# A change to a kernel

A Trainium2 kernel in raw Bass. Each change is traced through the code before it is run; then its result is given, and at the end why.

## The inputs

From the reference program:

~~~python
kernel_name = 'mk_gnn_ffn_d4_gnn_r8_32a928'
~~~

The reference program's inputs, by name, type and shape:

~~~text
x: float32 [256, 768]
src: int32 [4096]
dst: int32 [4096]
edge_type_3: int32 [4096]
L0_gnn_query_embs: float32 [8, 64, 768]
L0_gnn_W_rel1: float32 [3, 768, 768]
L0_gnn_W_root1: float32 [768, 768]
L0_gnn_b1: float32 [768]
L0_gnn_W_rel2: float32 [3, 768, 768]
L0_gnn_W_root2: float32 [768, 768]
L0_gnn_b2: float32 [768]
L0_gnn_Wg: float32 [768, 1536]
L0_gnn_bg: float32 [768]
L0_gnn_Wq: float32 [768, 1536]
L0_gnn_bq: float32 [768]
L0_ffn_g1: float32 [768]
L0_ffn_b1: float32 [768]
L0_ffn_g2: float32 [768]
L0_ffn_b2: float32 [768]
L0_ffn_Wr: float32 [768]
L0_ffn_br: float32 []
L0_ffn_Wq: float32 [768, 768]
L0_ffn_bq: float32 [768]
L0_ffn_Wk: float32 [768, 768]
L0_ffn_bk: float32 [768]
L0_ffn_Wv: float32 [768, 768]
L0_ffn_bv: float32 [768]
L0_ffn_Wo: float32 [768, 768]
L0_ffn_bo: float32 [768]
L0_ffn_Wm: float32 [768, 768]
L0_ffn_bm: float32 [768]
L0_ffn_W1: float32 [768, 384]
L0_ffn_bf1: float32 [384]
L0_ffn_W2: float32 [384, 768]
L0_ffn_bf2: float32 [768]
L1_gnn_W1: float32 [768, 1024]
L1_gnn_a_src1: float32 [4, 256]
L1_gnn_a_dst1: float32 [4, 256]
L1_gnn_b1: float32 [1024]
L1_gnn_g1: float32 [1024]
L1_gnn_be1: float32 [1024]
L1_gnn_Wr1: float32 [768, 1024]
L1_gnn_br1: float32 [1024]
L1_gnn_W2: float32 [1024, 768]
L1_gnn_a_src2: float32 [1, 768]
L1_gnn_a_dst2: float32 [1, 768]
L1_gnn_b2: float32 [768]
L1_gnn_g2: float32 [768]
L1_gnn_be2: float32 [768]
L1_gnn_Wr2: float32 [1024, 768]
L1_gnn_br2: float32 [768]
L1_ffn_Wr: float32 [8, 768]
L1_ffn_Wi: float32 [8, 384, 768]
L1_ffn_bi: float32 [8, 384]
L1_ffn_Wo: float32 [8, 768, 384]
L1_ffn_bo: float32 [8, 768]
L2_gnn_W1: float32 [1024, 768]
L2_gnn_att_src1: float32 [8, 128]
L2_gnn_att_dst1: float32 [8, 128]
L2_gnn_b1: float32 [1024]
L2_gnn_W2: float32 [768, 1024]
L2_gnn_att_src2: float32 [1, 768]
L2_gnn_att_dst2: float32 [1, 768]
L2_gnn_b2: float32 [768]
L2_ffn_gate_w: float32 [8, 768]
L2_ffn_gate_b: float32 [8]
L2_ffn_W1: float32 [8, 768, 768]
L2_ffn_B1: float32 [8, 768]
L2_ffn_W3: float32 [8, 768, 768]
L2_ffn_B3: float32 [8, 768]
L2_ffn_W2: float32 [8, 384, 768]
L2_ffn_B2: float32 [8, 768]
L2_ffn_Ws1: float32 [768, 768]
L2_ffn_Bs1: float32 [768]
L2_ffn_Ws3: float32 [768, 768]
L2_ffn_Bs3: float32 [768]
L2_ffn_Ws2: float32 [384, 768]
L2_ffn_Bs2: float32 [768]
L3_gnn_W: float32 [64, 64]
L3_gnn_attn_l: float32 [1, 12, 64]
L3_gnn_attn_r: float32 [1, 12, 64]
L3_gnn_W_res: float32 [64, 64]
L3_ffn_W_qkv: float32 [2304, 768]
L3_ffn_b_qkv: float32 [2304]
L3_ffn_W_gate: float32 [8, 768]
L3_ffn_b_gate: float32 [8]
L3_ffn_A: float32 [8, 16, 768]
L3_ffn_B_lora: float32 [8, 2304, 16]
L3_ffn_W_proj: float32 [768, 768]
L3_ffn_b_proj: float32 [768]
~~~

## The kernel

This version passes the check below. Parts that the changes do not touch are left out, as marked.

~~~python
from contextlib import ExitStack
import concourse.bass as bass
from concourse import mybir
P = 128
F32 = mybir.dt.float32
BF16 = mybir.dt.bfloat16
FR = mybir.dt.float32r
I32 = mybir.dt.int32
I16 = mybir.dt.int16
ALU = mybir.AluOpType
ACT = mybir.ActivationFunctionType
AX = mybir.AxisListType
N = 256
D = 768
# ... lines 15 to 22 left out
WARM = (7, 8, 8, 8, 8)
# ... lines 24 to 44 left out
def _plan():
    def rgcn(n):
        return [[("root" + n, "Wroot" + n, None, 6, "V")] + [("rel" + n + str(r), "Wrel" + n, r, 6, "V") for r in range(3)],
                [("gh" + n, "Wgh", None, 6, "V")],
# ... lines 49 to 62 stand in the diff
            main.append(("f2c" + str(e - 1), "f2W2", e - 1, 3, "V"))
        main.append(("f2b" + str(e), *(("f2W3", e) if e < 8 else ("f2Ws3", None)), 6, "V"))
    main.append(("f2c7", "f2W2", 7, 3, "V"))
    main.append(("f2c8", "f2Ws2", None, 3, "V"))
# ... lines 67 to 73 left out
        for label, name, index, n, low in part:
# ... lines 75 to 86 left out
TILES, UNITS, FIRST, CLOSER = _plan()
class Sem:
    def __init__(self, handle, step=1):
        self.handle, self.step, self.count, self.point = handle, step, 0, {}
# ... lines 91 to 93 left out
    def also(self, *name):
        if name:
            assert self.point.get(name, self.count) == self.count, name
            self.point[name] = self.count
        return self.handle, self.step
# ... lines 99 to 109 left out
    def wait_ge(self, sem, *name):
        assert name or sem is self.own
        if isinstance(self.e, Tally):
            return
        value = sem.point[name] if name else sem.count
        if value > self.seen.get(id(sem), 0):
            self.e.wait_ge(sem.handle, value)
            self.seen[id(sem)] = value
def build(nc, dr, out, qgr):
    ctx = ExitStack()
    with ctx:
# ... lines 121 to 131 left out
        X = sb("X", 1536)
        XN = sb("XN", 1536)
# ... lines 134 to 142 left out
        with nc.sbuf_tensor("pad", [P, 8192], F32), nc.sbuf_tensor("AS", [P, 3072], FR) as AS, \
                nc.sbuf_tensor("XS", [P, 3072], FR) as XS, nc.sbuf_tensor("GS", [P, 3072], FR) as GS:
# ... lines 145 to 150 left out
        pe, act, vec, pool = newsem("pe_done"), newsem("act_done"), newsem("vec_done"), newsem("pool_done")
# ... lines 152 to 154 left out
        x_in, cols_in, edges_in, query_in, lora_in, stored = (newsem(n, 16) for n in (
# ... lines 156 to 161 left out
        T, A, V, G, L = Port(pe), Port(act), Port(vec), Port(pool), Port()
        x3 = X[:, :].rearrange("p (m f) -> p m f", m=2)
        xn3 = XN[:, :].rearrange("p (m f) -> p m f", m=2)
        XT = XTt[:, :].rearrange("p (k n) -> p k n", k=KT)
        AhT = AhTt[:, :].rearrange("p (r k n) -> p r k n", r=3, k=2)
        L3, L13 = (t[:, :].rearrange("p (m s) -> p m s", m=2) for t in (LOGS, LOGS1))
        ASv, XSv, GSv = (v[:, :].rearrange("p (a k n) -> p a k n", a=2, k=6) for v in (AS, XS, GS))
        HSv = HS[:, :].rearrange("p (a k n) -> p a k n", a=2, k=8)
        GH = [GS[:, 1536 * i:1536 * (i + 1)].rearrange("p (a k n) -> p a k n", a=2, k=3) for i in range(2)]
        def col(name, i=0, n=None):
            a, w = COLS[name]
            return cp[:, a + i:a + i + (w - i if n is None else n)]
# ... lines 174 to 177 left out
        def sm(name, n):
            if name not in smalls:
                at = sum(k for _, k in smalls.values())
                assert at + n <= 2560
                smalls[name] = (at, n)
            at, k = smalls[name]
            assert k == n, name
            return SM[:, at:at + n]
        def sm2(name, n):
            return sm(name, 2 * n).rearrange("p (m e) -> p m e", m=2)
# ... lines 188 to 200 left out
        def bank_at(i, name, *free):
            for sem, *point in held.get(i, ()):
                T.wait_ge(sem, *point)
            held[i] = free
            bank_of[name] = i
            return banks[i]
# ... lines 207 to 209 left out
        def ps(*name):
            return banks[bank_of[name]]
# ... lines 212 to 214 left out
        def w_hi(i, n=1):
            return WH[:, TILES[i].pair * TILE:(TILES[i].pair + n) * TILE]
        def w_lo(i, n=1):
            return WL[:, TILES[i].pair * TILE:(TILES[i].pair + n) * TILE]
        def low(i):
            return lo if TILES[i].low == "V" else log
        def ahead(i):
            return min(TILES[i].end, i + NPAIR)
        def feed_act(upto):
            for i in range(A.fed, upto):
                t = TILES[i]
                A.wait_ge(landed[t.unit % NRAW], t.unit)
                if t.owner is not None:
                    A.wait_ge(pe, "w", t.owner)
                A.e.activation(w_hi(i), w_raw(i), ACT.Copy).then_inc(*hi("w", i))
            A.fed = max(A.fed, upto)
        def feed_vec(upto):
            for i in range(V.fed, upto):
                if TILES[i].low == "V":
                    V.wait_ge(hi, "w", i)
                    V.e.tensor_tensor(w_lo(i), w_raw(i), w_hi(i), ALU.subtract).then_inc(*lo("w", i))
            V.fed = max(V.fed, upto)
        def feed_pool(upto):
            for i in range(G.fed, upto):
                if TILES[i].low == "G":
                    G.wait_ge(hi, "w", i)
                    G.e.tensor_tensor(w_lo(i), w_raw(i), w_hi(i), ALU.subtract).then_inc(*log("w", i))
            G.fed = max(G.fed, upto)
        def load_units(upto):
            for u in range(L.fed, len(UNITS)):
# ... lines 245 to 247 left out
                src = dr[name] if index is None else dr[name][index]
# ... lines 249 to 259 left out
        def load_row(name, width, free=None, parts=None):
# ... lines 261 to 272 left out
        def three_N(wh, wl, x):
            return [(x[0], wh), (x[0], wl), (x[1], wh)]
        def mm(o, pairs, first=True, last=True, lint=False):
            n = len(pairs)
            for i, (l, r) in enumerate(pairs):
                ins = T.e.matmul(o, l, r, start=i == 0 and first, stop=i == n - 1 and last, skip_group_check=lint)
            return ins
        def tr(o, i):
            n = i.shape[0]
            return T.e.transpose(o, i, ident[0:n, 0:n])
        def xs_at(k):
            return XSv[:, 0, k, :], XSv[:, 1, k, :]
        def gs_at(k):
            return GSv[:, 0, k, :], GSv[:, 1, k, :]
        def gh_at(i):
            return lambda k: (GH[i][:, 0, k, :], GH[i][:, 1, k, :])
        def pe_gemm_T(name, t0, f0, f1, xs, free, before=None, more=None, at_=None):
            for f in range(f0, f1):
                b = bank((name, f), free(f)) if at_ is None else bank_at(at_[f % len(at_)], (name, f), free(f))
                T.wait_ge(low(t0 + f), "w", t0 + f)
                wh, wl = w_hi(t0 + f), w_lo(t0 + f)
# ... lines 294 to 302 left out
        def pe_gemm_N(name, t0, kt, nn, xs, free, before=None, more=None, wide=512, c0=0):
            i = t0
            hold = {}
            for c in range(c0, c0 + nn, 256):
                n = 2 if kt == 6 else 1
                h = c % wide
                for m in range(2):
                    if h == 0:
                        hold[m] = bank((name, c, m), free(c, m))
                    T.wait_ge(low(i + n - 1), "w", i + n - 1)
                    o = hold[m][:, h:h + 256]
                    ms = slice(m * P, (m + 1) * P)
                    for k in range(kt):
                        if before is not None and c == 0 and m == 0:
                            before(k)
                        if kt == 6:
                            wh, wl = (v.rearrange("p (t k c) -> p t k c", t=2, k=6)[:, :, k, :]
                                      for v in (w_hi(i, 2), w_lo(i, 2)))
                        else:
                            wh, wl = (v.rearrange("p (k c) -> p k c", k=kt)[:, k, :] for v in (w_hi(i), w_lo(i)))
                        x = xs(k)
                        ins = mm(o, three_N(wh, wl, (x[0][:, ms], x[1][:, ms])), k == 0, k == kt - 1 and more is None)
                    if more is not None:
                        ins = mm(o, more(m, c, c + 256), False, True)
                    ins.then_inc(*pe(name, c, m))
                for j in range(i, i + n):
                    pe.also("w", j)
                i += n
        def pe_lin8(name, t0, us, free, before, at_, between=None):
            for u in us:
                bs = [bank_at(at_[u][m], (name, u, m), free(u, m)) for m in range(2)]
                for k in range(8):
# ... lines 335 to 337 left out
                    T.wait_ge(low(i), "w", i)
                    if u == us[0]:
                        before(k)
                    wh, wl = w_hi(i)[:, j * 256:(j + 1) * 256], w_lo(i)[:, j * 256:(j + 1) * 256]
                    for m in range(2):
                        ms = slice(m * P, (m + 1) * P)
                        ins = mm(bs[m][:, 0:256], three_N(wh, wl, (HSv[:, 0, k, ms], HSv[:, 1, k, ms])), k == 0, k == 7)
                        if k == 7:
                            ins.then_inc(*pe(name, u, m))
                            if m and j == 2:
# ... lines 348 to 353 stand in the diff
            else:
                bs = [bank_at(at_[j], (name, 2 * j), *free(2 * j)) for j in range(kt // 2)]
            for m in range(2):
                before(m)
                for k in range(kt):
                    h = (k % 2) * 256
                    ins = tr(bs[k // 2][:, h + m * P:h + (m + 1) * P], src[:, m, k * P:(k + 1) * P])
                    if m and k % 2:
                        ins.then_inc(*pe(name, k - 1))
        def warm(name, n):
            b = bank(("warm", name), (pe, "warm", name))
            T.wait_ge(cols_in, "cols")
            for _ in range(n):
                ins = T.e.matmul(b[:, 0:256], ident, iota[:, 0:256], start=True, stop=True)
            ins.then_inc(*pe("warm", name))
        def two(b):
            return b[:, :].rearrange("p (k n) -> p k n", k=2)
        def fetch(name, f):
            A.wait_ge(vec, "tiny")
            A.e.activation(sm("fetch" + name, 1), sm("tiny", 1), f).then_inc(*act())
# ... lines 374 to 377 left out
        def act_upper(h, src, *name):
            A.e.activation(h, src, ACT.Copy).then_inc(*act("upper", *name))
        def vec_lower(l, src, h, *name):
            V.wait_ge(act, "upper", *name)
            V.e.tensor_tensor(l, src, h, ALU.subtract).then_inc(*vec("lower", *name))
        def act_gemm(t0, n, evac=None, f0=0):
# ... lines 384 to 388 left out
        def vec_gemm(t0, n, evac=None, f0=0):
# ... lines 390 to 394 left out
        def act_gemm_N(name, t0, kt, nn, evac=None):
            for j, c in enumerate(range(0, nn, 256)):
                feed_act(ahead(t0 + j * (2 if kt == 6 else 1)))
                if evac is not None and (c % 512 or c + 256 >= nn):
                    for m in range(2):
                        evac(name, m, c - c % 512, c + 256)
        def vec_gemm_N(name, t0, kt, nn, evac):
            for j, c in enumerate(range(0, nn, 256)):
                feed_vec(ahead(t0 + j * (2 if kt == 6 else 1)))
                if c % 512 or c + 256 >= nn:
                    for m in range(2):
                        evac(name, m, c - c % 512, c + 256)
        def part(name, c0, c1, m):
            return bank_of[name, c0, m], (name, c1 - 256, m)
        def n_out(name, c0, c1, m):
            return banks[bank_of[name, c0, m]][:, 0:c1 - c0]
        def vec_stats(name, src, F, before):
            half = F // 2
            for m in range(2):
                before(m)
                for c in range(2):
                    V.e.bn_stats(sm((name, "st", m), 12)[:, 6 * c:6 * c + 6],
                                 src[:, m, c * half:(c + 1) * half]).then_inc(*vec())
        def xstat(name, m, c0, c1):
            V.wait_ge(vec)
            for c in range(c0 // 256, c1 // 256):
                V.e.bn_stats(sm((name, "st", m), 18)[:, 6 * c:6 * c + 6], x3[:, m, 256 * c:256 * (c + 1)]).then_inc(*vec())
        def vec_moments(name, n):
            ag, rs = sm2((name, "ag"), 2), sm((name, "rs"), 2)
            V.wait_ge(vec)
            for m in range(2):
                V.e.bn_aggr(ag[:, m, :], sm((name, "st", m), n)).then_inc(*vec(name, "moments", m))
            V.wait_ge(act, name, "sqrt")
            V.e.reciprocal(rs, rs).then_inc(*vec())
            V.wait_ge(vec)
        def act_sqrt(name, then=None):
            fetch(name, ACT.Sqrt)
            A.wait_ge(vec, name, "moments", 1)
            A.wait_ge(cols_in, "cols")
            A.e.activation(sm((name, "rs"), 2), sm2((name, "ag"), 2)[:, :, 1], ACT.Sqrt,
                           bias=col("eps")).then_inc(*act(name, "sqrt"))
            if then is not None:
                fetch(name + "then", then)
        def vec_norm(name, src, dst, F):
            ag, rs = sm2((name, "ag"), 2), sm((name, "rs"), 2)
            for m in range(2):
                V.e.tensor_scalar(dst[:, m, 0:F], src[:, m, 0:F], ag[:, m, 0:1], rs[:, m:m + 1],
                                  ALU.subtract, ALU.mult).then_inc(*vec(name, m))
        def vec_ln(name, src, dst, F, stats=None):
            if stats is not None:
# ... lines 445 to 450 stand in the diff
        dcode = wk(16832, a=32)
        NB = 10
        oh = [wk(at, a=512).bitcast(BF16) for at in (*range(3072, 6144, 512), *range(14592, 16640, 512))]
# ... lines 454 to 463 left out
        def adj_sync():
# ... lines 465 to 469 left out
            L.e.dma_start(x3, dr["x"].rearrange("(m p) f -> p m f", p=P)).then_inc(*x_in("x"))
            L.e.dma_start(XN[:, 0:1024], dr["pick"]).then_inc(*pick_in("pick"))
            L.e.dma_start(cp[:, :], dr["cols"]).then_inc(*cols_in("cols"))
# ... lines 473 to 481 left out
        def adj_pe():
# ... lines 483 to 496 left out
            def queries(c, i0):
# ... lines 498 to 500 left out
                wh, wl = (v.rearrange("p (t k c) -> p t k c", t=2, k=6) for v in (w_hi(i, 2), w_lo(i, 2)))
                for k in range(6):
                    T.wait_ge(vec, "lower", "q", k)
                    for m in range(4):
                        ms = slice(m * P, (m + 1) * P)
# ... lines 506 to 634 left out
        def rgcn_pe(n):
# ... lines 636 to 644 left out
            def products(t0, bs, first, last, at, before):
                for f in range(6):
                    o = bs[f // 2][:, (f % 2) * 256:(f % 2) * 256 + 256]
                    T.wait_ge(low(t0 + f), "w", t0 + f)
                    wh, wl = w_hi(t0 + f), w_lo(t0 + f)
# ... lines 650 to 675 left out
        def rgcn_act(n):
            t0 = FIRST["root" + n]
            def x_in_(k):
                src = XT if n == "1" else hT
# ... lines 680 to 689 left out
                act_upper(pair_of(AG_IN[r], 0, f), two(ps("ag" + n, r, f)), "ag" + n, r, f)
# ... lines 691 to 708 left out
            for f in range(6):
# ... lines 710 to 715 left out
                A.e.activation(hT[:, f, :], ps("hid" + n, f // 2)[:, (f % 2) * 256:(f % 2) * 256 + 256], ACT.Relu,
                               bias=col("g0b" + n, f, 1)).then_inc(*act("hid" + n, f))
# ... lines 718 to 720 left out
        def rgcn_vec(n):
            t0 = FIRST["root" + n]
            def x_in_(k):
                src = XT if n == "1" else hT
                vec_lower(pair_of(XSv, 1, k), src[:, k:k + 2, :], pair_of(XSv, 0, k), "x" + n, k)
            def aggregate(r, f):
                vec_lower(pair_of(AG_IN[r], 1, f), two(ps("ag" + n, r, f)), pair_of(AG_IN[r], 0, f), "ag" + n, r, f)
# ... lines 728 to 748 left out
        def gate_sync(n):
            last, nxt = FIRST["gh" + n], FIRST["root2" if n == "1" else "f0q"]
            def before(b):
                return (n, b - 2) if b >= 2 else ("1", b + 6) if n == "2" else None
# ... lines 753 to 1195 left out
        fq, fk, fv, fom, fw1 = (FIRST["f0" + n] for n in ("q", "k", "v", "om", "w1"))
# ... lines 1197 to 1203 left out
        def l0ffn_pe():
# ... lines 1205 to 1242 left out
            for c in range(0, 768, 256):
# ... lines 1244 to 1246 left out
                for part_ in range(2):
# ... lines 1248 to 1250 left out
                    wh, wl = (v.rearrange("p (t k c) -> p t k c", t=2, k=6) for v in (w_hi(i, 2), w_lo(i, 2)))
                    for m in range(2):
                        o = ob[m][:, h:h + 256]
                        ms = slice(m * P, (m + 1) * P)
# ... lines 1255 to 1260 left out
                        if part_ == 0:
                            T.wait_ge(*row_sem("f0bom"))
                            T.wait_ge(vec, "mT")
                            ins = mm(o, [(mT[0:2, ms], row("f0bom")[0:2, c:c + 256])], False, False, True)
                        ins.then_inc(*pe("om", c, part_, m))
                    for j in (i, i + 1):
                        pe.also("w", j)
                    i += 2
            warm("f0c", WARM[2])
# ... lines 1270 to 1277 stand in the diff
                if after is not None:
                    A.wait_ge(*after)
                for i in range(2):
                    A.e.activation(nT[:, k + i, :], two(ps(name, k))[:, i, :], ACT.Identity, bias=col(be, k + i, 1),
                                   scale=col(g, k + i, 1)).then_inc(*act())
                act.also(name, k)
# ... lines 1284 to 1289 left out
        def affine_vec(name, g, be, after=None):
# ... lines 1291 to 1293 left out
            for i in range(2):
                V.e.tensor_scalar(nT[:, 2 + i, :], two(ps(name, 2))[:, i, :], col(g, 2 + i, 1), col(be, 2 + i, 1),
                                  ALU.mult, ALU.add).then_inc(*vec())
# ... lines 1297 to 1299 left out
        def l0ffn_act():
# ... lines 1301 to 1303 left out
            A.wait_ge(vec, "f0a", "moments", 1)
            A.wait_ge(vec, "tiny")
            A.e.activation(sm(("f0b", "rs"), 2), sm2(("f0a", "ag"), 2)[:, :, 1], ACT.Sqrt,
                           bias=sm("eps2", 1), scale=1.00001).then_inc(*act("f0b", "sqrt"))
            A.e.activation(sm(("f0a", "rs"), 2), sm2(("f0a", "ag"), 2)[:, :, 1], ACT.Sqrt,
                           bias=col("eps")).then_inc(*act("f0a", "sqrt"))
# ... lines 1310 to 1312 left out
            A.e.activation(srow, ps("z0")[:, 0:256], ACT.Sigmoid, bias=col("f0br")).then_inc(*act("srow"))
            A.wait_ge(vec, "f0bq8")
            act_gemm(fq, 6, lambda f: A.e.activation(f0qA[:, f, :], ps("f0q", f)[:, 0:256], ACT.Identity,
                                                     bias=sm("f0bq8", 6)[:, f:f + 1], scale=-0.125).then_inc(*act("f0q", f)))
            act_gemm(fk, 6, lambda f: A.e.activation(f0kA[:, f, :], ps("f0k", f)[:, 0:256], ACT.Identity,
                                                     bias=col("f0bk", f, 1)).then_inc(*act("f0k", f)))
# ... lines 1319 to 1323 left out
            def beside(i):
                if i == 2:
                    A.wait_ge(pool, "mix")
                    act_upper(GSv[:, 0, :, :], mixT, "mix")
            pair_act(att0, beside)
            for c in range(0, 12, 2):
                feed_act(ahead(fom + c))
            act_sqrt("f0c", ACT.Gelu)
            affine_act("nT1", "f0g2", "f0b2", (pe, "om", 512, 1, 1))
            def gelu(k):
                A.e.activation(gtmp[:, k, :], ps("f0u", k)[:, 0:256], ACT.Gelu, bias=col("f0bf1", k, 1)).then_inc(*act("gelu", "f0", k))
# ... lines 1335 to 1341 stand in the diff
            V.wait_ge(vec)
            for m in range(2):
                V.e.bn_aggr(ag[:, m, :], sm(("f0a", "st", m), 18)).then_inc(*vec("f0a", "moments", m))
            V.wait_ge(act, "f0b", "sqrt")
            V.e.reciprocal(twice, twice).then_inc(*vec())
            V.wait_ge(vec)
            for m in range(2):
                V.e.tensor_scalar(HN[:, m, :], x3[:, m, :], ag[:, m, 0:1], twice[:, m:m + 1],
                                  ALU.subtract, ALU.mult).then_inc(*vec("f0b", m))
            V.wait_ge(act, "f0a", "sqrt")
            V.e.reciprocal(once, once).then_inc(*vec())
            V.wait_ge(vec)
            affine_vec("nT0", "f0g1", "f0b1")
            for m in range(2):
                V.e.tensor_scalar(xn3[:, m, :], x3[:, m, :], ag[:, m, 0:1], once[:, m:m + 1],
                                  ALU.subtract, ALU.mult).then_inc(*vec("f0a", m))
            V.wait_ge(cols_in, "cols")
            V.e.tensor_scalar(sm("f0bq8", 6), col("f0bq"), -0.125, None, ALU.mult).then_inc(*vec("f0bq8"))
# ... lines 1360 to 1368 left out
            V.e.reciprocal(ssum, ssum).then_inc(*vec())
# ... lines 1370 to 1377 left out
            V.e.tensor_scalar(pooled, pooled, ssum, None, ALU.mult).then_inc(*vec("pooled"))
# ... lines 1379 to 1398 left out
            for k in range(6):
                V.wait_ge(vec, "pooled")
                V.e.scalar_tensor_tensor(out=mixT[:, k, :], in0=srow, scalar=pooled[:, k:k + 1], in1=nT[:, k, :],
                                         op0=ALU.mult, op1=ALU.add).then_inc(*vec("mixT", k))
# ... lines 1403 to 1420 left out
            for c in range(0, 768, 256):
                feed_vec(ahead(fom + c // 256 * 4))
                feed_vec(ahead(fom + c // 256 * 4 + 2))
                if c:
                    c0 = c - c % 512
                    for m in range(2):
                        V.wait_ge(pe, "om", c, 1, m)
                        V.wait_ge(pool, "lower", "mix")
                        V.e.tensor_tensor(hx[:, m, c0:c + 256], ps("om", c0, m)[:, 0:c + 256 - c0], xn3[:, m, c0:c + 256],
                                          ALU.add).then_inc(*vec("hx", c0, m))
            vec_ln("f0c", hx, xn3, D, lambda m: V.wait_ge(vec, "hx", 512, m))
            affine_vec("nT1", "f0g2", "f0b2", (pe, "om", 512, 1, 1))
            for k in range(3):
                feed_vec(ahead(fw1 + k))
                vec_lower(GH[0][:, 1, k, :], gtmp[:, k, :], GH[0][:, 0, k, :], "gelu", "f0", k)
            V.wait_ge(*row_sem("f0bf2"))
# ... lines 1437 to 1449 stand in the diff
            G.wait_ge(vec, "mrow")
            G.e.tensor_tensor(mixT, mixT, mrow.unsqueeze(1).broadcast_to((P, 6, 256)), ALU.mult).then_inc(*pool("mix"))
            G.wait_ge(act, "upper", "mix")
            G.e.tensor_tensor(GSv[:, 1, :, :], mixT, GSv[:, 0, :, :], ALU.subtract).then_inc(*pool("lower", "mix"))
# ... lines 1454 to 1554 left out
        def gat_vec(g, evac, at=nothing):
# ... lines 1556 to 1597 left out
        def xl_dots(g, name, m, c, rows_, count):
            V.wait_ge(pe, name, c, m)
            for h in range(c // g.C, (c + 256) // g.C):
                dots(g, ps(name, c, m)[:, h * g.C - c:(h + 1) * g.C - c], m, h, rows_, count)
            vec.also(name + "dots", c, m)
# ... lines 1603 to 1674 left out
        def xs_pe(name):
            pe_to_T(name + "T", xn3, KT, lambda m: T.wait_ge(vec, name, m), lambda k: [(vec, "lower", name, k)])
        def xs_act(name):
            for k in range(0, 6, 2):
                A.wait_ge(pe, name + "T", k)
                act_upper(pair_of(XSv, 0, k), two(ps(name + "T", k)), name, k)
        def xs_vec(name):
            for k in range(0, 6, 2):
                V.wait_ge(pe, name + "T", k)
                vec_lower(pair_of(XSv, 1, k), two(ps(name + "T", k)), pair_of(XSv, 0, k), name, k)
        def xt_pool(name):
            for k in range(0, 6, 2):
                G.wait_ge(vec, "lower", name, k)
                G.e.tensor_tensor(XT[:, k:k + 2, :], pair_of(XSv, 0, k), pair_of(XSv, 1, k), ALU.add).then_inc(*pool(name + "T", k))
        w1, wr1, w2, wr2 = (FIRST["g1" + n] for n in ("W1", "Wr1", "W2", "Wr2"))
        g1xl = wk(0, m=2, f=1024)
# ... lines 1691 to 1707 left out
            load_row("g1ad2", 768, (vec, "g1a_rows"))
            load_units(wr2 + 8)
            load_row("g1b2", 768, (vec, "g1a_o", 1, 2))
            load_row("g1g2", 768, (vec, "g1b_rows"))
# ... lines 1712 to 1722 stand in the diff
                if i in (-1, 0, 2, 4):
                    skip(*{-1: (0, 1), 0: (1, 3), 2: (3, 4), 4: (4, 5)}[i])
            gat_pe(gat1, lambda o, h: as_rows(gat1, o, h), lambda: T.wait_ge(act, "g1xl", 768, 1), at)
            skip(5, 7)
# ... lines 1727 to 1749 left out
        def xl_act(name, t0, xl):
            feed_act(ahead(t0))
            for c in range(0, 768, 256):
                feed_act(ahead(t0 + c // 128 + 2))
                xl_out(name, xl, c)
        def xl_out(name, xl, c):
            for m in range(2):
                A.wait_ge(vec, name + "dots", c, m)
                act_copy(xl[:, m, c:c + 256], ps(name, c, m)[:, 0:256], name, c, m)
# ... lines 1759 to 1768 stand in the diff
            vec.also(g.name + "dots")
        def xm_act(name, t0, xl):
            for u in range(3):
                lin8_feed(feed_act, t0, [u])
                if u < 2:
                    xm_out(name, xl, u)
        def xm_out(name, xl, u):
            for m in range(2):
# ... lines 1777 to 1784 stand in the diff
                act_gemm(wr1, f1, lambda f: A.e.activation(
                    rT[:, f, :], ps("g1r", f)[:, 0:256], ACT.Identity, bias=col("g1br1", f, 1)).then_inc(*act("g1r", f)), f0)
            def at(i):
                if i == -1:
                    xl_out("g1xl", g1xl, 768)
# ... lines 1790 to 1794 left out
            for k in range(0, 8, 2):
                A.wait_ge(pe, "h1T", k)
                for i in range(2):
                    A.e.activation(h1T[:, k + i, :], two(ps("h1T", k))[:, i, :], ACT.Relu, bias=col("g1be1", k + i, 1),
                                   scale=col("g1g1", k + i, 1)).then_inc(*act())
                act.also("h1", k)
            skip(7, 8)
            for k in range(0, 8, 2):
                A.wait_ge(vec, "h1sum", k)
                act_upper(HSv[:, 0, k:k + 2, :], h1T[:, k:k + 2, :], "h1", k)
            xm_act("g1xm", w2, g1xl2)
            fetch("g1exp2", ACT.Exp)
            one_act(gat1b, "g1xm", g1xl2)
            lin8_feed(feed_act, wr2, [0])
# ... lines 1809 to 1816 stand in the diff
            def at(i):
                if i in (0, 1, 2, 4, 5):
                    skip(*{0: (0, 2), 1: (2, 3), 2: (3, 4), 4: (4, 5), 5: (5, 6)}[i])
            add = scale_add(g1o, lambda m, c: row("g1b1")[:, c], 256, lambda: V.wait_ge(*row_sem("g1b1")))
# ... lines 1821 to 1835 left out
            count = []
# ... lines 1837 to 1859 left out
            ag, rr = sm2(("g1l2", "ag"), 2), sm(("g1l2", "rs"), 2)
            V.wait_ge(*row_sem("g1g2"))
            for m in range(2):
                V.e.scalar_tensor_tensor(out=g1o2[:, m, :], in0=g1o2[:, m, :], scalar=ag[:, m, 0:1],
                                         in1=row("g1g2")[:, 0:768], op0=ALU.subtract, op1=ALU.mult).then_inc(*vec("g1g2", m))
            V.wait_ge(vec)
            for m in range(2):
                V.e.scalar_tensor_tensor(out=x3[:, m, :], in0=g1o2[:, m, :], scalar=rr[:, m:m + 1], in1=x3[:, m, :],
                                         op0=ALU.mult, op1=ALU.add).then_inc(*vec("g1x", m))
            lin8_feed(feed_vec, wr2, [1])
            for m in range(2):
                xstat("f1a", m, 0, 256)
            skip_out(1)
# ... lines 1873 to 1882 stand in the diff
                pool.also("g1rows" if n == "g1be2" else n)
        def logits_pe(name, wname, tname):
            b = bank((name,), (vec, name + "raw"))
            wvw = col(wname).rearrange("p (k e) -> p k e", k=6)
            T.wait_ge(pool, tname + "T", 4)
            for m in range(2):
                ins = mm(b[:, 8 * m:8 * m + 8], [(XT[:, k, m * P:(m + 1) * P], wvw[:, k, :]) for k in range(6)])
# ... lines 1890 to 1892 left out
        def top2_rank(name, val, n, m):
# ... lines 1894 to 1901 left out
            V.e.tensor_tensor(q[:, m, :, :], q[:, m, :, :], lt8[:, 0:n, 0:n], ALU.mult).then_inc(*vec())
# ... lines 1903 to 1944 left out
        def bias_pe(name, n, width):
            T.wait_ge(vec, name + "cT")
            T.wait_ge(*row_sem(width))
            for m in range(2):
                for c0, c1 in ((0, 512), (512, 768)):
                    b = bank((name + "b", m, c0), (vec, name + "b", m, c0))
                    mm(b[:, 0:c1 - c0], [(XN[0:n, m * P:(m + 1) * P], row(width)[0:n, c0:c1])]).then_inc(
# ... lines 1952 to 1962 left out
        def split_pe(e):
            return lambda k: T.wait_ge(vec, "lower", "gelu", e, k)
        def f1up(e):
            return FIRST["f1up" + str(e)]
        def f1dn(e):
            return FIRST["f1dn" + str(e)]
# ... lines 1969 to 1972 left out
        def l1ffn_pe():
            warm("f1a", WARM[4])
            xs_pe("f1a")
            def down(e):
                pe_gemm_N(("f1d", e), f1dn(e), 3, 768, gh_at(e % 2), lambda c, m: (vec, "f1d", e, c, m), split_pe(e))
# ... lines 1978 to 1983 left out
            down(0)
            comb_pe("f1", lg, 8)
            up(2, 0, 3)
            bias_pe("f1", 8, "f1bo")
            down(1)
# ... lines 1989 to 1995 stand in the diff
            for e in range(8):
                def gelu(k):
                    if e:
                        A.wait_ge(vec, "lower", "gelu", e - 1, k)
                    A.e.activation(gtmp[:, k, :], ps(("f1u", e), k)[:, 0:256], ACT.Gelu,
                                   bias=col("f1bi", e * 3 + k, 1)).then_inc(*act("gelu", e, k))
                    if e >= 2:
                        A.wait_ge(pe, ("f1d", e - 2), 512, 1)
                    A.wait_ge(act)
                    act_upper(GH[e % 2][:, 0, k, :], gtmp[:, k, :], "gelu", e, k)
                act_gemm(f1up(e), 3, gelu)
                if e == 1:
# ... lines 2008 to 2014 stand in the diff
            def down(e):
                def out_(name, m, c0, c1):
                    xv = x3[:, m, c0:c1]
                    V.wait_ge(pe, name, c1 - 256, m)
                    if e:
# ... lines 2020 to 2028 stand in the diff
                    V.e.tensor_copy(lg, logits("f1z")).then_inc(*vec("f1zraw"))
                    top2_rank("f1", lg, 8, 0)
                elif part_ == 1:
# ... lines 2032 to 2034 left out
                else:
                    V.wait_ge(act, "f1exp")
                    V.e.tensor_tensor(lg, lg, sm2("f1sel", 8), ALU.mult).then_inc(*vec())
                    vec_norm8("f1", lg)
                    vec.also("f1comb")
            for e in range(8):
                if e == 2:
                    comb_vec("f1", 8)
                for k in range(3):
# ... lines 2044 to 2046 left out
                    vec_lower(GH[e % 2][:, 1, k, :], gtmp[:, k, :], GH[e % 2][:, 0, k, :], "gelu", e, k)
                if e == 1:
                    route(2)
                if e == 2:
                    bias_vec("f1", "f1d")
                if e:
                    down(e - 1)
# ... lines 2054 to 2059 stand in the diff
        g2xl2 = wk(0, m=2, f=768)
        gat2 = Gat("g2a_", 8, 128, g2xl, 6144, L3, (4, 5, 6, 7))
        gat2b = Gat("g2b_", 1, 768, g2xl2, 6144, L3, None)
        def l2gnn_sync():
            load_units(v1 + 10)
# ... lines 2065 to 2071 left out
        def h2_turn(k0, i):
            bs = [bank_at(i + j, ("h2T", k0 + 2 * j), (vec, "lower", "h2", k0 + 2 * j)) for j in range(2)]
            for m in range(2):
                T.wait_ge(vec, "g2a_o", m, k0)
                for k in range(4):
                    h = (k % 2) * 256
                    ins = tr(bs[k // 2][:, h + m * P:h + (m + 1) * P], g2o[:, m, (k0 + k) * P:(k0 + k + 1) * P])
# ... lines 2079 to 2089 stand in the diff
            gat_pe(gat2, lambda o, h: as_rows(gat2, o, h), lambda: T.wait_ge(act, "g2xl", 768, 1), at)
            def between(u, k):
                if (u, k) == (0, 4):
                    h2_turn(4, 2)
# ... lines 2094 to 2096 left out
            one_turn(gat2b, 1, 2)
            T.wait_ge(act, "g2xm", 2, 1)
            one_agg(gat2b, 0, (4, 5))
# ... lines 2100 to 2107 stand in the diff
                if i == -1:
                    xl_out("g2xl", g2xl, 768)
            gat_act(gat2, at)
            for k in range(0, 8, 2):
                A.wait_ge(pe, "h2T", k)
                A.e.activation(HSv[:, 0, k:k + 2, :], two(ps("h2T", k)), ACT.Relu).then_inc(*act("h2", k))
            xm_act("g2xm", v2, g2xl2)
# ... lines 2115 to 2122 stand in the diff
                V.wait_ge(act, "h2", k)
                V.e.scalar_tensor_tensor(out=HSv[:, 1, k:k + 2, :], in0=two(ps("h2T", k)), scalar=0.0,
                                         in1=HSv[:, 0, k:k + 2, :], op0=ALU.max, op1=ALU.subtract).then_inc(*vec("lower", "h2", k))
            def at(i):
# ... lines 2127 to 2132 left out
            count = []
            for u in range(3):
# ... lines 2135 to 2137 left out
                if u == 1:
                    V.wait_ge(*row_sem("g2b2"))
                    V.e.tensor_tensor(x3, x3, bcast2("g2b2"), ALU.add).then_inc(*vec("g2x"))
            one_vec(gat2b)
            add = scale_add(x3, lambda m, c: x3[:, m, c], 768, lambda: V.wait_ge(vec, "g2x"))
# ... lines 2143 to 2157 left out
        def l2ffn_pe():
            warm("f2a", WARM[4])
            xs_pe("f2a")
            def down(e):
                pe_gemm_N(("f2d", e), f2("c", e), 3, 768, gh_at(e % 2), lambda c, m: (vec, "f2d", e, c, m),
                          lambda k: T.wait_ge(vec, "lower", "f2g", e, k))
# ... lines 2164 to 2177 left out
        def l2ffn_act():
            act_sqrt("f2a")
            xs_act("f2a")
            for e in range(9):
                i = e % 2
                def first(f):
# ... lines 2184 to 2186 left out
                    A.e.activation(hb[i][:, f, :], ps(("f2a", e), f)[:, 0:256], ACT.Identity,
                                   bias=b1).then_inc(*act("f2h", e, f))
# ... lines 2189 to 2207 left out
        def l2ffn_vec():
            vec_ln("f2a", x3, xn3, D)
            xs_vec("f2a")
            def down(e):
                def out_(name, m, c0, c1):
                    xv = x3[:, m, c0:c1]
                    V.wait_ge(pe, name, c1 - 256, m)
                    if e:
                        V.wait_ge(vec, *(("f2d", e - 1, c0, m) if e > 1 else ("f2b", m, c0)))
                    if e < 8:
                        V.e.scalar_tensor_tensor(out=xv, in0=n_out(name, c0, c1, m), scalar=comb9[:, m, e:e + 1], in1=xv,
                                                 op0=ALU.mult, op1=ALU.add).then_inc(*vec("f2d", e, c0, m))
                    else:
                        V.e.tensor_tensor(xv, xv, n_out(name, c0, c1, m), ALU.add).then_inc(*vec("f2d", e, c0, m))
                        xstat("g3a", m, c0, c1)
                vec_gemm_N(("f2d", e), f2("c", e), 3, 768, out_)
# ... lines 2224 to 2359 left out
        def l3gnn_vec():
# ... lines 2361 to 2374 left out
            def out_(m, h0, h1, c0, c1, p, den):
                n = h1 - h0
                V.e.tensor_tensor(g3o[:, m, h0 * 64:h1 * 64].rearrange("p (h c) -> p h c", h=n),
                                  p.rearrange("p (h c) -> p h c", h=n),
                                  den[:, h0:h1].unsqueeze(2).broadcast_to((P, n, 64)), ALU.mult).then_inc(*vec())
# ... lines 2380 to 2404 left out
        def l3ffn_pe():
# ... lines 2406 to 2408 left out
            def q_base(f):
# ... lines 2410 to 2413 left out
                wh, wl = w_hi(zq + f), w_lo(zq + f)
# ... lines 2415 to 2452 left out
        def l3ffn_act():
# ... lines 2454 to 2462 left out
            for f in range(6):
                A.e.activation(f3qA[:, f, :], ps("f3q", f // 2)[:, (f % 2) * 256:(f % 2) * 256 + 256], ACT.Identity,
                               bias=sm("f3bq8", 6)[:, f:f + 1], scale=-0.125).then_inc(*act("f3q", f))
            act_gemm(zk, 6, lambda f: A.e.activation(f3kA[:, f, :], ps("f3k", f)[:, 0:256], ACT.Identity,
                                                     bias=col("f3bk", f, 1)).then_inc(*act("f3k", f)))
# ... lines 2468 to 2702 left out
def kernel(**inputs):
# ... lines 2704 to 2707 left out
    dr = {k: nc.dram_tensor(k + "_in", v.shape, mybir.dt.from_np(v.dtype), kind="ExternalInput").ap()
# ... lines 2709 to 2714 left out
~~~

## The check

Each version is built for the chip and then run in the instruction-level simulator with its race detector on. The run must end, and the outputs must be finite and agree with the reference within bounds. A version can fail by a data race, a semaphore race, a deadlock, NaN or inf, wrong values, a read of memory that it has not written, or a refusal by the build. The simulator fills memory that was never written with NaN and refuses most reads of bytes that still belong to an earlier tile.

## Change 1, to the kernel above

~~~diff
--- before.py
+++ after.py
@@ -49,14 +49,14 @@
                 [("qh" + n, "Wqh", None, 6, "V"), ("qq" + n, "Wqq", None, 6, "GGGGVV")]]
     main = [("f0q", "f0Wq", None, 6, "V"), ("f0k", "f0Wk", None, 6, "V"), ("f0v", "f0Wv", None, 6, "V"),
             ("f0om", "f0Wom", None, 12, "V"), ("f0w1", "f0W12", None, 6, "V"),
-            ("g1W1", "g1W1", None, 8, "V"), ("g1Wr1", "g1Wr1", None, 8, "V"),
+            ("g1W1", "g1W1", None, 8, "VVGGVVVV"), ("g1Wr1", "g1Wr1", None, 8, "V"),
             ("g1W2", "g1W2", None, 8, "V"), ("g1Wr2", "g1Wr2", None, 8, "V")]
     for e in range(8):
         main.append(("f1up" + str(e), "f1Wi", e, 3, "V"))
         if e:
             main.append(("f1dn" + str(e - 1), "f1Wo", e - 1, 3, "V"))
     main.append(("f1dn7", "f1Wo", 7, 3, "V"))
-    main += [("g2W1", "g2W1", None, 8, "V"), ("g2W2", "g2W2", None, 8, "V")]
+    main += [("g2W1", "g2W1", None, 8, "VVGGVVVV"), ("g2W2", "g2W2", None, 8, "V")]
     for e in range(9):
         main.append(("f2a" + str(e), *(("f2W1", e) if e < 8 else ("f2Ws1", None)), 6, "V"))
         if 0 < e < 8:
@@ -348,6 +348,74 @@
                                 pe.also("w", i)
                         elif m and j == 2:
                             ins.then_inc(*pe("w", i))
+        def pe_halves(name, t0, xs, free, before, ln, at_):
+            for m in range(2):
+                ms = slice(m * P, (m + 1) * P)
+                for c in range(0, 768, 256):
+                    if m and c == 512:
+                        half_turn(ln, 0, at_)
+                    if c % 512 == 0:
+                        b = bank_at(2 * m + c // 512, (name, c, m), free(c, m))
+                    i = t0 + c // 256
+                    T.wait_ge(low(i), "w", i)
+                    wh, wl = (v.rearrange("p (k c) -> p k c", k=3) for v in (w_hi(i), w_lo(i)))
+                    for k in range(3):
+                        if m == 0 and c == 0:
+                            before(k)
+                        x = xs(k)
+                        ins = mm(b[:, c % 512:c % 512 + 256], three_N(wh[:, k, :], wl[:, k, :], (x[0][:, ms], x[1][:, ms])),
+                                 k == 0, k == 2)
+                    ins.then_inc(*pe(name, c, m))
+                    if m:
+                        pe.also("w", i)
+        def halves_act(ln, t0):
+            feed_act(t0 + 4)
+            fetch(ln, ACT.Sqrt)
+            half_sqrt(ln, 0)
+            feed_act(t0 + 6)
+            for k in (0, 2):
+                half_upper(ln, 0, k)
+            feed_act(t0 + 7)
+            half_sqrt(ln, 1)
+            half_upper(ln, 0, 4)
+            for k in range(0, 6, 2):
+                half_upper(ln, 1, k)
+        def halves_vec(ln, t0, evac):
+            feed_vec(t0 + 4)
+            for c0, c1 in ((0, 512), (512, 768)):
+                evac(0, c0, c1)
+                xstat(ln, 0, c0, c1)
+            half_ln(ln, 0)
+            half_norm(ln, 0, x3)
+            feed_vec(t0 + 6)
+            evac(1, 0, 512)
+            for k in range(0, 6, 2):
+                half_lower(ln, 0, k)
+            xstat(ln, 1, 0, 512)
+            evac(1, 512, 768)
+            xstat(ln, 1, 512, 768)
+            half_ln(ln, 1)
+            half_norm(ln, 1, x3)
+            for k in range(0, 6, 2):
+                half_lower(ln, 1, k)
+        XL_AT = {(0, 0): 4, (256, 0): 5, (0, 1): 2, (256, 1): 3, (512, 0): 0, (512, 1): 1, (768, 0): 6, (768, 1): 7}
+        def pe_xl(name, t0, ln):
+            for c, m in XL_AT:
+                i = t0 + c // 128
+                b = bank_at(XL_AT[c, m], (name, c, m), (act, name, c, m))
+                T.wait_ge(low(i + 1), "w", i + 1)
+                wh, wl = (v.rearrange("p (t k c) -> p t k c", t=2, k=6) for v in (w_hi(i, 2), w_lo(i, 2)))
+                ms = slice(m * P, (m + 1) * P)
+                for k in range(6):
+                    if (c, m, k) == (256, 0, 3):
+                        half_turn(ln, 1, (7, 0, 1))
+                    T.wait_ge(vec, "lower", ln, m, k - k % 2)
+                    x = xs_at(k)
+                    ins = mm(b[:, 0:256], three_N(wh[:, :, k, :], wl[:, :, k, :], (x[0][:, ms], x[1][:, ms])), k == 0, k == 5)
+                ins.then_inc(*pe(name, c, m))
+                if m:
+                    for j in (i, i + 1):
+                        pe.also("w", j)
         def pe_to_T(name, src, kt, before, free, at_=None):
             if at_ is None:
                 bs = [bank((name, 2 * j), *free(2 * j)) for j in range(kt // 2)]
@@ -445,6 +513,41 @@
                 vec_stats(name, src, F, stats)
             vec_moments(name, 12 if stats is not None else 18)
             vec_norm(name, src, dst, F)
+        def half_ln(name, m, n=18):
+            V.wait_ge(vec)
+            V.e.bn_aggr(sm2((name, "ag"), 2)[:, m, :], sm((name, "st", m), n)).then_inc(*vec(name, "moments", m))
+        def half_sqrt(name, m):
+            A.wait_ge(vec, name, "moments", m)
+            A.wait_ge(cols_in, "cols")
+            A.e.activation(sm((name, "rs"), 2)[:, m:m + 1], sm2((name, "ag"), 2)[:, m, 1:2], ACT.Sqrt,
+                           bias=col("eps")).then_inc(*act(name, "sqrt", m))
+        def half_norm(name, m, src):
+            ag, rs = sm2((name, "ag"), 2), sm((name, "rs"), 2)
+            V.wait_ge(act, name, "sqrt", m)
+            V.e.reciprocal(rs[:, m:m + 1], rs[:, m:m + 1]).then_inc(*vec())
+            V.wait_ge(vec)
+            for i, (c0, c1) in enumerate(((0, 256), (256, D))):
+                V.e.tensor_scalar(xn3[:, m, c0:c1], src[:, m, c0:c1], ag[:, m, 0:1], rs[:, m:m + 1],
+                                  ALU.subtract, ALU.mult).then_inc(*vec(name, m, i))
+        def half_turn(name, m, at_):
+            for k in range(0, 6, 2):
+                b = bank_at(at_[k // 2], (name + "T", m, k), (vec, "lower", name, m, k))
+                if k < 4:
+                    T.wait_ge(vec, name, m, k // 2)
+                for j in range(2):
+                    ins = tr(b[:, j * P:(j + 1) * P], xn3[:, m, (k + j) * P:(k + j + 1) * P])
+                ins.then_inc(*pe(name + "T", m, k))
+        def half_of_x(name, m, k):
+            return ps(name + "T", m, k)[:, 0:256].rearrange("p (k n) -> p k n", k=2)
+        def half_upper(name, m, k):
+            A.wait_ge(pe, name + "T", m, k)
+            act_upper(XSv[:, 0, k:k + 2, m * P:(m + 1) * P], half_of_x(name, m, k), name, m, k)
+        def half_lower(name, m, k):
+            V.wait_ge(pe, name + "T", m, k)
+            vec_lower(XSv[:, 1, k:k + 2, m * P:(m + 1) * P], half_of_x(name, m, k),
+                      XSv[:, 0, k:k + 2, m * P:(m + 1) * P], name, m, k)
+            if m:
+                vec.also("lower", name, k)
         ei = wk(16640, a=96).bitcast(I32)
         io16 = wk(16896, a=384).bitcast(I16)
         ef = wk(16736, a=96)
@@ -1270,8 +1373,8 @@
             pe_to_T("nT1", xn3, KT, lambda m: T.wait_ge(vec, "f0c", m), lambda k: [(vec if k == 2 else act, "nT1", k)])
             pe_gemm_T("f0u", fw1, 0, 3, xs_at, lambda f: (act, "gelu", "f0", f),
                       lambda k: T.wait_ge(vec, "lower", "nT1", k - k % 2))
-            pe_gemm_N("f0d", fw1 + 3, 3, 768, gh_at(0), lambda c, m: (vec, "f0d", c - c % 512, m),
-                      lambda k: T.wait_ge(vec, "lower", "gelu", "f0", k))
+            pe_halves("f0d", fw1 + 3, gh_at(0), lambda c, m: (vec, "f0d", c, m),
+                      lambda k: T.wait_ge(vec, "lower", "gelu", "f0", k), "g1a", (4, 5, 6))
         def affine_act(name, g, be, after=None):
             for k in (0, 4):
                 A.wait_ge(pe, name, k)
@@ -1335,7 +1438,7 @@
                 A.wait_ge(act)
                 act_upper(GH[0][:, 0, k, :], gtmp[:, k, :], "gelu", "f0", k)
             act_gemm(fw1, 3, gelu)
-            act_gemm_N("f0d", fw1 + 3, 3, 768)
+            halves_act("g1a", fw1 + 3)
         def l0ffn_vec():
             feed_vec(fq + NPAIR - 1)
             ag, once, twice = sm2(("f0a", "ag"), 2), sm(("f0a", "rs"), 2), sm(("f0b", "rs"), 2)
@@ -1437,13 +1540,12 @@
             V.e.tensor_tensor(x3, x3, hx, ALU.add).then_inc(*vec())
             V.wait_ge(vec)
             V.e.tensor_tensor(x3, x3, bcast2("f0bf2"), ALU.add).then_inc(*vec("f0x"))
-            def down(name, m, c0, c1):
-                V.wait_ge(pe, name, c1 - 256, m)
+            def down(m, c0, c1):
+                V.wait_ge(pe, "f0d", c1 - 256, m)
                 V.wait_ge(vec, "f0x")
-                V.e.tensor_tensor(x3[:, m, c0:c1], x3[:, m, c0:c1], n_out(name, c0, c1, m),
+                V.e.tensor_tensor(x3[:, m, c0:c1], x3[:, m, c0:c1], n_out("f0d", c0, c1, m),
                                   ALU.add).then_inc(*vec("f0d", c0, m))
-                xstat("g1a", m, c0, c1)
-            vec_gemm_N("f0d", fw1 + 3, 3, 768, down)
+            halves_vec("g1a", fw1 + 3, down)
         def l0ffn_pool():
             G.wait_ge(vec, "f0v", 512, 1)
             G.wait_ge(vec, "mixT", 5)
@@ -1712,11 +1814,8 @@
         def hs_before(name):
             return lambda k: T.wait_ge(vec, "lower", name, k - k % 2)
         def l1gnn_pe():
-            warm("g1a", WARM[4])
-            xs_pe("g1a")
+            pe_xl("g1xl", w1, "g1a")
             turn[0] = 0
-            pe_gemm_N("g1xl", w1, 6, 1024, xs_at, lambda c, m: (act, "g1xl", c, m),
-                      lambda k: T.wait_ge(vec, "lower", "g1a", k - k % 2), wide=256)
             def skip(f0, f1):
                 pe_gemm_T("g1r", wr1, f0, f1, xs_at, lambda f: (act, "g1r", f), at_=(6, 7) if f0 else (3,))
             def at(i):
@@ -1759,10 +1858,9 @@
         def xl_vec(g, name, t0, rows_):
             count = []
             feed_vec(ahead(t0))
-            for c in range(0, 1024, 256):
-                for m in range(2):
-                    xl_dots(g, name, m, c, rows_, count)
-                if c < 768:
+            for c, m in XL_AT:
+                xl_dots(g, name, m, c, rows_, count)
+                if m and c < 768:
                     feed_vec(ahead(t0 + c // 128 + 2))
             V.wait_ge(vec)
             vec.also(g.name + "rows")
@@ -1777,8 +1875,6 @@
                 A.wait_ge(vec, name + "dots", u, m)
                 act_copy(xl[:, m, u * 256:(u + 1) * 256], ps(name, u, m)[:, 0:256], name, u, m)
         def l1gnn_act():
-            act_sqrt("g1a")
-            xs_act("g1a")
             xl_act("g1xl", w1, g1xl)
             fetch("g1exp", ACT.Exp)
             def skip(f0, f1):
@@ -1809,8 +1905,6 @@
             act_sqrt("g1l2")
             lin8_feed(feed_act, wr2, [1, 2])
         def l1gnn_vec():
-            vec_ln("g1a", x3, xn3, D)
-            xs_vec("g1a")
             xl_vec(gat1, "g1xl", w1, ("g1as1", "g1ad1"))
             def skip(f0, f1):
                 vec_gemm(wr1, f1, None, f0)
@@ -1873,10 +1967,11 @@
             lin8_feed(feed_vec, wr2, [2])
             skip_out(2)
         def l1gnn_pool():
+            feed_pool(w1 + 4)
             for n in ("g1br2", "g1be2"):
                 G.wait_ge(*row_sem(n))
                 for m in range(2):
-                    G.wait_ge(vec, "g1a", m)
+                    G.wait_ge(vec, "g1a", m, 1)
                     if n == "g1be2":
                         G.wait_ge(pool, "g1br2", m)
                     G.e.tensor_tensor(x3[:, m, :], x3[:, m, :], row(n)[:, 0:768], ALU.add).then_inc(*pool(n, m))
@@ -1989,7 +2084,7 @@
             for e in range(3, 8):
                 up(e, 0, 3)
                 down(e - 1)
-            down(7)
+            pe_halves(("f1d", 7), f1dn(7), gh_at(1), lambda c, m: (vec, "f1d", 7, c, m), split_pe(7), "g2a", (4, 5, 6))
         def l1ffn_act():
             act_sqrt("f1a", ACT.Gelu)
             xs_act("f1a")
@@ -2008,7 +2103,7 @@
                     act_softmax8("f1", lg)
                 if e:
                     act_gemm_N(None, f1dn(e - 1), 3, 768)
-            act_gemm_N(None, f1dn(7), 3, 768)
+            halves_act("g2a", f1dn(7))
         def l1ffn_vec():
             vec_ln("f1a", x3, xn3, D)
             xs_vec("f1a")
@@ -2020,9 +2115,10 @@
                         V.wait_ge(vec, *(("f1d", e - 1, c0, m) if e > 1 else ("f1b", m, c0)))
                     V.e.scalar_tensor_tensor(out=xv, in0=n_out(name, c0, c1, m), scalar=lg[:, m, e:e + 1], in1=xv,
                                              op0=ALU.mult, op1=ALU.add).then_inc(*vec("f1d", e, c0, m))
-                    if e == 7:
-                        xstat("g2a", m, c0, c1)
-                vec_gemm_N(("f1d", e), f1dn(e), 3, 768, out_)
+                if e < 7:
+                    vec_gemm_N(("f1d", e), f1dn(e), 3, 768, out_)
+                else:
+                    halves_vec("g2a", f1dn(7), lambda m, c0, c1: out_(("f1d", 7), m, c0, c1))
             def route(part_):
                 if part_ == 0:
                     V.wait_ge(pe, "f1z")
@@ -2054,6 +2150,7 @@
             down(7)
         def l1ffn_pool():
             xt_pool("f1a")
+            feed_pool(FIRST["g2W1"] + 4)
         v1, v2 = FIRST["g2W1"], FIRST["g2W2"]
         g2xl = wk(0, m=2, f=1024)
         g2o = wk(2048, m=2, f=1024)
@@ -2079,11 +2176,8 @@
                     if m and k % 2:
                         ins.then_inc(*pe("h2T", k0 + k - 1))
         def l2gnn_pe():
-            warm("g2a", WARM[4])
-            xs_pe("g2a")
+            pe_xl("g2xl", v1, "g2a")
             turn[0] = 0
-            pe_gemm_N("g2xl", v1, 6, 1024, xs_at, lambda c, m: (act, "g2xl", c, m),
-                      lambda k: T.wait_ge(vec, "lower", "g2a", k - k % 2), wide=256)
             def at(i):
                 if i == 9:
                     h2_turn(0, 0)
@@ -2100,8 +2194,6 @@
             one_agg(gat2b, 1, (6, 7))
             turn[0] = 0
         def l2gnn_act():
-            act_sqrt("g2a")
-            xs_act("g2a")
             xl_act("g2xl", v1, g2xl)
             fetch("g2exp", ACT.Exp)
             def at(i):
@@ -2115,8 +2207,6 @@
             fetch("g2exp2", ACT.Exp)
             one_act(gat2b, "g2xm", g2xl2)
         def l2gnn_vec():
-            vec_ln("g2a", x3, xn3, D)
-            xs_vec("g2a")
             xl_vec(gat2, "g2xl", v1, ("g2as1", "g2ad1"))
             def h2_lower(k):
                 V.wait_ge(pe, "h2T", k)
~~~

### Trace

1. The hunks, in order.
 - `_plan`: g1W1 and g2W1 become `"VVGGVVVV"`, so tiles 2 and 3 of each get their low half from GpSimd, counted on `log`.
 - New `pe_halves`: banks 0 to 3, tiles t0..t0+2, all of row half m=0, then m=1, with `half_turn(ln, 0, at_)` before (c=512, m=1).
 - New `halves_act` and `halves_vec`: ScalarE and VectorE sides, touching `rs`, `ag`, x3, xn3, XS and WH/WL.
 - New `XL_AT` and `pe_xl`: eight banks and `half_turn(ln, 1, (7, 0, 1))`.
 - New `half_ln`, `half_sqrt`, `half_norm`, `half_turn`, `half_upper`, `half_lower`.
 - l0ffn: PE, ACT and DVE down projections use the halves forms.
 - l1gnn: warm, `xs_*`, `act_sqrt` and `vec_ln` are removed; `xl_vec` walks `XL_AT`; the pool calls `feed_pool(w1 + 4)` and waits on `(vec, "g1a", m, 1)`.
 - l1ffn: expert 7 uses the halves forms, and its pool feeds g2W1.
 - l2gnn: the same removals as l1gnn.

2. Low halves. Let t0 = fw1+3, so w1 = t0+3. `feed_pool(w1 + 4)` reaches w1+2 and w1+3, which are t0+5 and t0+6. `G.wait_ge(hi, "w", i)` needs ScalarE's high halves, and `feed_act(t0 + 7)` issues both. `pe_xl` waits `low(i + 1)`: for (0, m) that is `lo` of w1+1, for (256, m) it is `log` of w1+3. Each pair has one producer, and a wait on the later tile's count covers the earlier tile. The raw-slot release in `load_units` is left out, so nothing is concluded from it.

3. Banks in `pe_halves`. `2 * m + c // 512` gives 0, 0, 1 for m=0 and 2, 2, 3 for m=1. `bank_at` runs at c=0 and c=512 only, with `free` = (vec, "f0d", c, m). The evacuation increments `vec("f0d", c0, m)` for c0 = 0 and 512, so the names exist. Does the start at c=256 in bank 0 damage c=0? The c=0 group has already closed with k=2, and the PSUM page says that `first_mm` clears bits and not data. The sums of columns 0..255 stay.

4. Does the first turn on PE wait for something later on PE? `half_turn(ln, 0)` waits `(vec, "g1a", 0, 0)` and `(…, 0, 1)`. VectorE gets there after `evac(0, 0, 512)` and `evac(0, 512, 768)`, which need the m=0 products at c=256 and c=512, both issued earlier on PE. `half_norm` needs `act("g1a", "sqrt", 0)`. ScalarE issues it after `feed_act(t0 + 4)` and a fetch, and it needs only `moments, 0`. The first turn is reachable. It puts transposes k=0, 2, 4 in banks 4, 5, 6.

5. ScalarE after `half_sqrt(ln, 0)`, in issue order: `feed_act(t0 + 6)`; `for k in (0, 2): half_upper(ln, 0, k)`; `feed_act(t0 + 7)`; `half_sqrt(ln, 1)`; `half_upper(ln, 0, 4)`; then the uppers of m=1. NPAIR's value is left out. Even if the feeds need the release of tiles t0, t0+1 and t0+2, PE gives those in its m=1 pass, the last of them at c=512 right after the turn, without a wait on ScalarE beyond what it has already issued. ScalarE therefore reaches `half_sqrt(ln, 1)`.

6. VectorE after `half_norm(ln, 0, x3)`: `feed_vec(t0 + 6)`, `evac(1, 0, 512)`, then `for k in range(0, 6, 2): half_lower(ln, 0, k)`, then `xstat(ln, 1, 0, 512)`, `evac(1, 512, 768)`, another `xstat`, and `half_ln(ln, 1)`. By hand:
 - k=0: `V.wait_ge(pe, "g1aT", 0, 0)`, then inside `vec_lower` `V.wait_ge(act, "upper", "g1a", 0, 0)`. ScalarE has issued it.
 - k=2: the same with `"upper", "g1a", 0, 2`, also issued.
 - k=4: it waits for `"upper", "g1a", 0, 4`.

7. Can `upper g1a 0 4` be met at that point? ScalarE issues it after `half_sqrt(ln, 1)`, whose first line is `A.wait_ge(vec, name, "moments", m)` with m=1. The only increment with that name is in `half_ln(ln, 1)`: `V.e.bn_aggr(...).then_inc(*vec(name, "moments", m))`. On VectorE that instruction stands after the three `half_lower(ln, 0, k)`. So VectorE waits for ScalarE's upper 4, and ScalarE, before that upper, waits for VectorE's moments 1.

8. Could a count let one of the waits through early? `Sem` gives each name the count at its own increment. The `act` value of `upper g1a 0 4` is one more than that of `sqrt, 1`, and only ScalarE's own instructions raise that semaphore. The `vec` value of `moments, 1` lies above every lower of half 0, with the xstat and evac increments between. The PSUM page states that the ScalarE and VectorE queues are strict FIFO, so neither blocked queue lets a later instruction pass. `seen` skips a wait only when a value at least as high was waited on already; ScalarE's last vec wait is `moments, 0`, and VectorE's last act wait is upper 2, both lower. The cycle stands.

9. Does some printed line make the upper of k=4 elsewhere? `xs_act("g1a")` is removed, and `half_upper` is called only in `halves_act`. Nothing breaks the cycle, and the second use (`"g2a"`, f1dn(7)) has the same shape.

10. The other places, briefly. In `pe_xl`, banks 4, 5, 2, 3, 0, 1, 6, 7 each wait on a lower or an evacuation of an earlier holder. The second turn waits for half 1's norms, which come after the stuck point. `half_turn` reads columns 0..255 after piece 0, and columns 256..767 after piece 1. `half_ln`'s own-engine wait covers `bn_stats`. The pool's in-place adds on x3 wait `(vec, "g1a", m, 1)`, the last reader of x3 in the norm. `bn_aggr`, the one-column Sqrt and the transposes have legal operands. No race or refusal appears ahead of the cycle.

11. Weighing. The ScalarE and VectorE cycle in the halves code is certain on every schedule, since it rests only on program order in two FIFO queues. It is met in the layer 0 FFN, before any output is stored. The forecast is a deadlock: VectorE at `half_lower("g1a", 0, 4)`, ScalarE at `half_sqrt("g1a", 1)`, and PE afterwards at the second turn.

Verdict before the run: it deadlocks (chance of passing: 3 in 100).

### Result

The version deadlocked.

~~~text
DeadlockException: Deadlock detected!
simulate(): machine quiescent with 59 timeline(s) still parked — deadlock:
  core 0 I-10510: parked on SemWait { wait: SyncWait { sync_type: semaphore, id: 102, ant_name: Some("vec_done"), wait_mode: sem_ge_imm, wait_value: Some(497), wait_reg: None }, receive_overhead_ns: 29 }
  core 0 I-105
~~~

## Trying a fix

Step 7 found it. The message's complete line is a wait for `vec_done` at 497, perhaps PE's second turn; it names no engine or label. A repair must issue upper 4 before `half_sqrt(ln, 1)`; `halves_act` serves `"g1a"` and `"g2a"` alike.

~~~diff
--- before.py
+++ after.py
@@ -374,9 +374,8 @@
             half_sqrt(ln, 0)
             feed_act(t0 + 6)
-            for k in (0, 2):
+            for k in range(0, 6, 2):
                 half_upper(ln, 0, k)
             feed_act(t0 + 7)
             half_sqrt(ln, 1)
-            half_upper(ln, 0, 4)
             for k in range(0, 6, 2):
                 half_upper(ln, 1, k)
~~~

Upper 4 then needs only the first turn's transposes, which PE issues without half 1's moments. VectorE can finish its three lowers and reach `half_ln(ln, 1)`, which frees the second Sqrt. Banks 4, 5, 6 still wait for the lowers, and no count or space total changes. The remaining risk is a fault hidden behind the deadlock, in the left-out raw-slot releases or in the new `pe_xl` order, whose printed waits trace clean. Chance of passing: 84 in 100.

The patched version passed the check.

The pass confirms that the order of the k=4 copy was the fault; the patched version was not run on a chip. The patch cures it, giving up at most the t0+6 high half's place before that copy. "A repair must" is too strong: lower 4 after `half_ln(ln, 1)` also breaks the cycle. "PE's second turn" is false: PE stops earlier, at (0, 0), k=4. "no count" changes holds for the totals only: upper 4 and Sqrt 1 swap `act` values.

## Why change 1 failed

The rule is that a cycle of semaphore waits between in-order queues never resolves. The order comes from the code, and the PSUM page of the Trainium skill states that both queues are strict FIFO. Before the change `act_sqrt` did one square root for both halves, and `xs_act` made its copies after it, so nothing interleaved. A chip would hang too, by the FIFO rule and the same waits (not run).

The trace in hindsight. The forecast of a deadlock was right, and step 7 decided it. Step 8 soundly excludes an early pass by count.
Step 11 is false in "PE afterwards at the second turn". In `pe_xl` the first group (0, 0) reaches k=4 and waits for `(vec, "lower", "g1a", 0, 4)`, which never comes; the turn stands later, at (256, 0, 3). Step 2 is false in "`feed_act(t0 + 7)` issues both": `feed_act(t0 + 6)` stands before it and leaves it at most t0+6. The high half of t0+5 is then made no later than step 2 assumes, so nothing else in the step changes.
The deadlock together with the patched version's pass bears out the cycle, and that pass finds no fault in the simulator in the places of step 10. Steps 2 and 5 set the left-out `load_units` releases and NPAIR aside without resting on a guess.

To carry over. When a change interleaves the parts of a stage across engines, list each queue's waits and increments in issue order. Check that no instruction another engine waits for stands behind a wait for a result which that engine, directly or through a third, makes only after its own wait.
